# A change to a kernel

A Trainium2 kernel in raw Bass. Each change is traced through the code before it is run; then its result is given, and at the end why.

## The inputs

From the reference program:

~~~python
kernel_name = 'mk_perceiver_d2_seqx_r8_659c73'
~~~

The reference program's inputs, by name, type and shape:

~~~text
x: float32 [128, 32, 128]
ctx_1024: float32 [128, 257, 128]
L0_xattn_qkv_w: float32 [384, 128]
L0_xattn_kv_y_w: float32 [256, 128]
L0_xattn_proj_w: float32 [128, 128]
L0_xattn_proj_b: float32 [128]
L0_xattn_q_norm_w: float32 [8]
L0_xattn_k_norm_w: float32 [8]
L0_attn_Wq: float32 [128, 128]
L0_attn_bq: float32 [128]
L0_attn_Wk: float32 [128, 128]
L0_attn_bk: float32 [128]
L0_attn_Wv: float32 [128, 128]
L0_attn_bv: float32 [128]
L0_attn_Wp: float32 [128, 128]
L0_attn_bp: float32 [128]
L0_attn_lambda_q1: float32 [8, 1, 8]
L0_attn_lambda_k1: float32 [8, 1, 8]
L0_attn_lambda_q2: float32 [8, 1, 8]
L0_attn_lambda_k2: float32 [8, 1, 8]
L0_ffn_gate_w: float32 [64, 128]
L0_ffn_w_gate: float32 [64, 96, 128]
L0_ffn_w_up: float32 [64, 96, 128]
L0_ffn_w_down: float32 [64, 128, 96]
L1_xattn_W_qa: float32 [8, 128, 128]
L1_xattn_b_qa: float32 [8, 128]
L1_xattn_W_ka: float32 [8, 128, 128]
L1_xattn_b_ka: float32 [8, 128]
L1_xattn_W_va: float32 [8, 128, 128]
L1_xattn_b_va: float32 [8, 128]
L1_xattn_W_qt: float32 [8, 128, 128]
L1_xattn_b_qt: float32 [8, 128]
L1_xattn_W_kt: float32 [8, 128, 128]
L1_xattn_b_kt: float32 [8, 128]
L1_xattn_W_vt: float32 [8, 128, 128]
L1_xattn_b_vt: float32 [8, 128]
L1_xattn_W_o: float32 [8, 128, 128]
L1_xattn_b_o: float32 [8, 128]
L1_xattn_W_ffn: float32 [8, 128, 128]
L1_xattn_b_ffn: float32 [8, 128]
L1_xattn_gamma: float32 [8, 128]
L1_xattn_beta: float32 [8, 128]
L1_xattn_gating_factor: float32 [8]
L1_attn_Wq: float32 [128, 128]
L1_attn_bq: float32 [128]
L1_attn_Wk: float32 [128, 128]
L1_attn_bk: float32 [128]
L1_attn_Wv: float32 [128, 128]
L1_attn_bv: float32 [128]
L1_attn_Wo: float32 [128, 128]
L1_attn_bo: float32 [128]
L1_ffn_ln1_g: float32 [128]
L1_ffn_ln1_b: float32 [128]
L1_ffn_w_qkv: float32 [128, 384]
L1_ffn_b_qkv: float32 [384]
L1_ffn_w_o: float32 [128, 128]
L1_ffn_b_o: float32 [128]
L1_ffn_ln2_g: float32 [128]
L1_ffn_ln2_b: float32 [128]
L1_ffn_gate_w: float32 [128, 8]
L1_ffn_gate_b: float32 [8]
L1_ffn_W1: float32 [8, 128, 512]
L1_ffn_b1: float32 [8, 512]
L1_ffn_W2: float32 [8, 512, 128]
L1_ffn_b2: float32 [8, 128]
~~~

## The kernel

This version passes the check below. Parts that the changes do not touch are left out, as marked.

~~~python
import concourse.bass as bass
from concourse import mybir
from contextlib import ExitStack
from concourse.alu_op_type import AluOpType as ALU
FP32 = mybir.dt.float32
FP32R = mybir.dt.float32r
ACT = mybir.ActivationFunctionType
AX = mybir.AxisListType
P = 128
B, N, D = 128, 32, 128
M = 257
BT = P // N
TILES = B // BT
SLOTS = 4
MANY = 8
WIDE = 512
LN_EPS, RMS_EPS = 1e-5, 1e-6
SQUARES = ["x_q", "x_k", "x_v", "c_k", "c_v", "x_o",
# ... lines 19 to 21 left out
           "m_q", "m_k", "m_v", "m_o"]
COLS = ["x_qn", "x_kn", "a_bq", "a_bk",
        "y_bqa", "y_bqas", "y_bqt", "y_bqts", "y_bka", "y_bkas", "y_bkt", "y_bkts", "y_gamma", "y_beta",
# ... lines 25 to 31 stand in the diff
        if k == name:
            return at, w
        at += w
    raise KeyError(name)
def load_four(nc, eng, row, at, top):
    return nc.values_load_multi_w_load_instructions(row[:, at:at + 4], engines=(eng,), min_val=0, max_val=top,
                                                     skip_runtime_bounds_check_because="the table is clamped when it is made")[1]
class Signal:
    def __init__(self, sem, per=1, first=0):
        self.sem, self.per, self.first = sem, per, first
    def upto(self, tile, n=None):
        return tile * self.per + (self.per if n is None else n) + self.first
    def given(self, tile, n=None):
        value = self.upto(tile, n)
        return not isinstance(value, int) or value > 0
def bc(ap, shape):
    return ap.broadcast_to(list(shape))
def copy(pool, out, in_, one):
    for _ in in_.shape[2:]:
        one = one.unsqueeze(1)
    return pool.tensor_tensor(out, in_, bc(one, in_.shape), ALU.mult)
def signals(nc, prefix, names):
    out = {}
    for item in names.split():
        name, *more = item.split(":")
        out[name] = Signal(nc.alloc_semaphore(name=f"{prefix}_{name}"), *map(int, more))
    return out
def release(nc, *groups):
    nc.clear_and_free_semaphores([signal.sem for group in groups for signal in group])
    nc.all_engine_barrier()
# ... lines 62 to 71 left out
def moments(dve, S, buf, slots, i, src, n="", after=None, each=True):
# ... lines 73 to 79 left out
            dve.wait_ge(S["done"].sem, S["done"].upto(t - len(slots)))
# ... lines 81 to 83 left out
    for s, t in slots:
        ins = dve.bn_aggr(mean[:, s, :], stats[:, s, :])
    ins.then_inc(S["mean" + n].sem, 1)
def normalize(dve, S, buf, slots, i, src, dst, n=""):
    _, mean, rstd = buf
# ... lines 89 to 91 left out
                          ALU.mult).then_inc(S["normed" + n].sem, 1)
def self_attention(nc, sh, prefix, cfg):
    x, W, cols, rows = sh["x"], sh["W"], sh["cols"], sh["rows"]
    ident, own4, quad = sh["ident"], sh["own4"], sh["quad"]
# ... lines 96 to 105 left out
    def row(k):
        return rows[:, ROWS.index(cfg[k]), :]
    twice = cfg.get("twice")
    S = signals(nc, prefix, "stats mean log rstd normed stats2 mean2 log2 rstd2 normed2 xT_turned xT qk_made q k "
                "kbd q_zeroed v_made vbd scored maxed shifted p inv p_turned pT mixed scaled biased o "
                "o_turned oT projected with_bias done:1:4")
    r = cfg.get("route")
    if r:
        R = signals(nc, prefix + "r", "stats mean log rstd normed turned xT logits_made logits top cut marked shifted exped "
                    "masked ranked based val found slots carry carried kept total part den inv weighted same scaled "
                    f"share ready gate_in:{16 if r.first else 32} own_bias")
        E, TOP, RK = r.E, r.TOP, P + r.E
    with ExitStack() as ctx:
        def sb(name, *shape):
            return ctx.enter_context(nc.sbuf_tensor(f"{prefix}_{name}", [P, SLOTS, *shape], FP32))
# ... lines 121 to 123 left out
        xn, xT = sb("xn", D), sb("xT", D)
# ... lines 125 to 131 left out
        if r:
            def rb(name, *shape):
                return ctx.enter_context(nc.sbuf_tensor(f"{prefix}r_{name}", [P, SLOTS, *shape], FP32))
# ... lines 135 to 144 left out
        ps = ctx.enter_context(nc.psum_tensor(f"{prefix}_ps", [P, SLOTS, 2, WIDE], FP32))
        block = ctx.enter_context(nc.Block())
# ... lines 147 to 164 left out
        if r:
            @block.sync
            def _(sp):
# ... lines 168 to 173 stand in the diff
                slots, _, _ = pair_of(j)
                for s, t in slots:
                    pe.wait_ge(R["normed"].sem, R["normed"].upto(t))
                    if j + 2 < STEPS:
                        pe.wait_ge(S["vbd"].sem, S["vbd"].upto(t + SLOTS))
# ... lines 179 to 184 left out
                    pe.wait_ge(R["xT"].sem, R["xT"].upto(t))
# ... lines 186 to 202 left out
                    pe.wait_ge(S["normed"].sem, S["normed"].upto(t))
                    pe.transpose(ps[:, s, 0, 0:P], xn[:, s, :], ident).then_inc(S["xT_turned"].sem, 1)
            def queries_and_keys(slots):
                for s, t in slots:
                    pe.wait_ge(S["xT"].sem, S["xT"].upto(t))
# ... lines 208 to 212 left out
            def values(slots):
                for s, t in slots:
                    for b in range(BT):
                        for h in range(HG):
                            mm = pe.matmul(ps[h * N:(h + 1) * N, s, 0, b * D:(b + 1) * D],
                                           xT[:, s, b * N:(b + 1) * N], w("v"), start=True, stop=True)
                    mm.then_inc(S["v_made"].sem, 1)
# ... lines 220 to 305 left out
                    act.wait_ge(S["xT_turned"].sem, S["xT_turned"].upto(t))
# ... lines 307 to 310 left out
                        act.activation(xT[:, s, :], ps[:, s, 0, 0:P], ACT.Copy).then_inc(S["xT"].sem, 1)
# ... lines 312 to 320 left out
                        act.activation(r_xT[:, s, :], ps[:, s, 0, 0:P], ACT.Copy).then_inc(R["xT"].sem, 1)
                    else:
                        act.activation(r_xT[:, s, :], ps[:, s, 0, 0:P], ACT.Identity, bias=r.bias, scale=r.scale)\
                            .then_inc(R["xT"].sem, 1)
# ... lines 325 to 395 left out
        def _(pool):
# ... lines 397 to 408 left out
                                       ALU.add).then_inc(S["done"].sem, 1)
# ... lines 410 to 412 left out
            def step(j, place, prev=True, more=True):
                if prev:
                    residual(slots_of(j - 1, 1 - place))
                keys(slots_of(j + 1, 1 - place))
            def finish():
                residual(slots_of(STEPS - 2, 0))
# ... lines 419 to 428 stand in the diff
        def _(dve):
            if cfg.get("lambda"):
                lam = ctx.enter_context(nc.sbuf_tensor(f"{prefix}_lam", [P, 1], FP32))
# ... lines 432 to 435 left out
            dve.sem_inc(S["done"].sem, SLOTS)
            acc = sh["acc"]
# ... lines 438 to 449 left out
            def values(slots):
                for s, t in slots:
                    dve.wait_ge(S["v_made"].sem, S["v_made"].upto(t))
                    v = ps[:, s, 0, :].rearrange("p (b h d) -> p b h d", b=BT, h=H)
                    dve.tensor_tensor(vbd[:, s, :, :, 0:HD], v, bc(quad.unsqueeze(1).unsqueeze(3), (P, BT, H, HD)),
                                      ALU.mult).then_inc(S["vbd"].sem, 1)
# ... lines 456 to 489 left out
                    dve.wait_ge(S["done"].sem, S["done"].upto(t - SLOTS))
# ... lines 491 to 495 left out
                    dve.wait_ge(S["done"].sem, S["done"].upto(t))
# ... lines 497 to 514 left out
                    dve.memset(top[:, mine, TOP:8], LOWEST).then_inc(R["cut"].sem, 1)
                    dve.wait_ge(R["cut"].sem, R["cut"].upto(j))
# ... lines 517 to 528 left out
                    ins = dve.tensor_tensor(r.bases[:, t, :], ps[:, s, 0, RK:RK + E], sh["region"][:, 0:E], ALU.add)
# ... lines 530 to 575 left out
                    .then_inc(R["share"].sem, 1)
                dve.wait_ge(R["share"].sem, R["share"].upto(j))
# ... lines 578 to 580 left out
                    dve.tensor_tensor(res[:, t, :], res[:, t, :], y1[:, s, :], ALU.add).then_inc(S["done"].sem, 1)
            def start():
                if r:
                    dve.tensor_copy(r.upper[:, :], sh["upper"])
# ... lines 585 to 643 left out
    step = Signal(nc.alloc_semaphore(name="lambda_step"))
# ... lines 645 to 664 left out
    x, W, cols, rows = sh["x"], sh["W"], sh["cols"], sh["rows"]
    ident, quad, pick, batch, same8 = sh["ident"], sh["quad"], sh["pick"], sh["batch"], sh["same8"]
# ... lines 667 to 678 left out
    S = signals(nc, "x", f"k_made:{BT} k_squared:{BT} kss:{BT} k_log:{BT} k_root:{BT} k:{BT} v_made:{BT} v:{BT} "
                f"kx_in:{BT} scored:{BT} maxed:{UN} exped:{UN} kept:{UN} turned:{UN} pT:{UN} mixed:{BT} "
                "stats mean log rstd normed xT_turned xT qk_made qk_squared qk_kept qkss qk_log qk_root qkn own_q "
                "q_wide own_made own_kept vx px_turned pxT mixed_all inv maskinv last_scaled spread spread_last masked halved "
                "summed o_made o_parts oT projected with_bias done")
    ctx_in = [Signal(nc.alloc_semaphore(name=f"x_ctx_in{s}"), 16) for s in range(2)]
    with ExitStack() as ctx:
        def sb(name, *shape):
            return ctx.enter_context(nc.sbuf_tensor(f"x_{name}", [P, *shape], FP32))
# ... lines 688 to 691 left out
        xn, xT = sb("xn", D), sb("xT", D)
# ... lines 693 to 706 left out
        ps_x = ctx.enter_context(nc.psum_tensor("x_ps_x", [P, WIDE], FP32))
        ps_y = ctx.enter_context(nc.psum_tensor("x_ps_y", [P, WIDE], FP32))
        block = ctx.enter_context(nc.Block())
# ... lines 710 to 724 left out
        def _(sp):
            def load(t, s):
                if S["v_made"].given(t - 2):
                    sp.wait_ge(S["v_made"].sem, S["v_made"].upto(t - 2))
                sp.dma_start(ctxT[:, s, :, :], d["ctx"][:, bass.ds(t * BT, BT), :]).then_inc(ctx_in[s].sem, 16)
            load(0, 0)
            load(1, 1)
            sh["load_later"](sp)
            with sp.Fori(1, TILES // 2) as i:
                load(i * 2, 0)
                load(i * 2 + 1, 1)
            sp.wait_ge(sh["later"].sem, sh["later"].upto(0))
# ... lines 737 to 807 left out
            def values(t, s, b):
                pe.wait_ge(S["k_log"].sem, S["k_log"].upto(t, b + 1))
                for c in range(MC):
                    mm = pe.matmul(ps_y[:, c * D:(c + 1) * D], ctxT[:, s, b, c * P:(c + 1) * P], w("c_v"),
                                   start=True, stop=True)
                mm.then_inc(S["v_made"].sem, 1)
# ... lines 814 to 819 left out
                pe.wait_ge(S["normed"].sem, S["normed"].upto(t))
                pe.transpose(ps_x[:, 0:P], xn[:, :], ident).then_inc(S["xT_turned"].sem, 1)
            def own_qk(t):
                pe.wait_ge(S["xT"].sem, S["xT"].upto(t))
# ... lines 824 to 944 left out
                act.wait_ge(S["xT_turned"].sem, S["xT_turned"].upto(t))
                act.activation(xT[:, :], ps_x[:, 0:P], ACT.Copy).then_inc(S["xT"].sem, 1)
# ... lines 947 to 1011 left out
                copy(pool, pl[:, s, 2 * p:2 * p + 2, b:b + 1], prob[:, p, :, ML:M], sh["one"]).then_inc(S["kept"].sem, 1)
# ... lines 1013 to 1077 left out
                    .then_inc(S["done"].sem, 1)
# ... lines 1079 to 1155 left out
                    dve.wait_ge(S["normed"].sem, S["normed"].upto(t - 1))
# ... lines 1157 to 1163 left out
                    dve.wait_ge(S["xT_turned"].sem, S["xT_turned"].upto(t - 1))
                dst = xn[:, :] if isinstance(t, int) else xn[:, :].unsqueeze(1)
                dve.tensor_scalar(dst, tile_of(x, t), mean[:, 0:1], rstd[:, :], ALU.subtract, ALU.mult)\
                    .then_inc(S["normed"].sem, 1)
# ... lines 1168 to 1250 left out
    x, W, cols, rows = sh["x"], sh["W"], sh["cols"], sh["rows"]
    ident, quad, pick, acc = sh["ident"], sh["quad"], sh["pick"], sh["acc"]
# ... lines 1253 to 1261 left out
    S = signals(nc, "y", f"ka_made:{BT} kt_made:{BT} ka_parts:{BT} kt_parts:{BT} ka:{BT} kt:{BT} v_made:{BT} v:{BT} "
                f"scored:{UN} maxed:{UN} exped:{UN} kept:{UN} turned:{UN} pT:{UN} mixed:{UN} "
                "stats mean log rstd normed z_kept xT_turned xT q_made q_parts qa qt wide_a wide_t last_made "
                "vl_biased vl pl_turned plT mixed_all inv maskinv masked o_made oT projected with_bias done "
                "last_zeroed last_kept row_masks:3 w_rounded ctx_rounded:4 ctx_split:4 rope_in gate_in gate_exped gate:4 "
                "weighed summed gathered")
    rows_in = [Signal(nc.alloc_semaphore(name=f"y_rows_in{s}"), 16 * TOP1) for s in range(2)]
    ctx_in = [Signal(nc.alloc_semaphore(name=f"y_ctx_in{s}"), 16) for s in range(2)]
    with ExitStack() as ctx:
        def sb(name, *shape, p=P, dt=FP32):
            return ctx.enter_context(nc.sbuf_tensor(f"y_{name}", [p, *shape], dt))
# ... lines 1273 to 1315 left out
            def load(t, s):
                if S["v_made"].given(t - 2):
                    sp.wait_ge(S["v_made"].sem, S["v_made"].upto(t - 2))
                sp.dma_start(ctxT[:, s, :, :], d["ctx"][:, bass.ds(t * BT, BT), :]).then_inc(ctx_in[s].sem, 16)
# ... lines 1320 to 1400 left out
            def values(t, s, j):
                pe.wait_ge(S["kt_parts"].sem, S["kt_parts"].upto(t, j + 1))
                for c in range(MC):
                    mm = products(pe, ps_x[:, c * 2 * D:(c + 1) * 2 * D], ctx_parts(s, j, c * P, (c + 1) * P),
                                  w_parts("y_va", "y_vt"))
                mm.then_inc(S["v_made"].sem, 1)
# ... lines 1407 to 1895 left out
def feed_forward(nc, sh):
    x, acc, W, cols, rows = sh["x"], sh["acc"], sh["W"], sh["cols"], sh["rows"]
    g, b = COLS.index("y_gamma"), COLS.index("y_beta")
    S = signals(nc, "z", "stats mean log rstd normed turned xT made biased relued done:1:8")
    with ExitStack() as ctx:
        def sb(name, *shape):
            return ctx.enter_context(nc.sbuf_tensor(f"z_{name}", [P, MANY, *shape], FP32))
        stats, mean, rstd, logv = sb("stats", 6), sb("mean", 2), sb("rstd", 1), sb("logv", 1)
        xn, xT, y1, y2 = sb("xn", D), sb("xT", D), sb("y1", D), sb("y2", D)
        ps = ctx.enter_context(nc.psum_tensor("z_ps", [P, MANY, WIDE], FP32))
        block = ctx.enter_context(nc.Block())
        @block.tensor
        def _(pe):
            with pe.Fori(0, TILES // MANY) as i:
                slots = [(s, i * MANY + s) for s in range(MANY)]
                for s, t in slots:
                    pe.wait_ge(S["normed"].sem, S["normed"].upto(t))
                    pe.transpose(ps[:, s, 0:P], xn[:, s, :], sh["ident"]).then_inc(S["turned"].sem, 1)
                for s, t in slots:
                    pe.wait_ge(S["xT"].sem, S["xT"].upto(t))
                    pe.matmul(ps[:, s, P:2 * P], xT[:, s, :], W[:, SQUARES.index("y_f"), :], start=True, stop=True)\
                        .then_inc(S["made"].sem, 1)
# ... lines 1918 to 1931 left out
        def _(pool):
            with pool.Fori(0, TILES // MANY) as i:
                for s in range(MANY):
                    t = i * MANY + s
                    pool.wait_ge(S["relued"].sem, S["relued"].upto(t))
                    pool.tensor_tensor(x[:, bass.ds(t, 1), :], x[:, bass.ds(t, 1), :], y2[:, s:s + 1, :], ALU.add)\
                        .then_inc(S["done"].sem, 1)
        @block.vector
        def _(dve):
            dve.sem_inc(S["done"].sem, MANY)
            with dve.Fori(0, TILES // MANY) as i:
                slots = [(s, i * MANY + s) for s in range(MANY)]
                moments(dve, S, (stats, mean, rstd), slots, i, lambda s, t: acc[:, t, :])
                normalize(dve, S, (stats, mean, rstd), slots, i, lambda s, t: acc[:, t, :], lambda s, t: xn[:, s, :])
                for s, t in slots:
                    dve.wait_ge(S["made"].sem, S["made"].upto(t))
                    dve.tensor_tensor(y1[:, s, :], ps[:, s, P:2 * P], rows[:, ROWS.index("y_bf"), :], ALU.add)\
                        .then_inc(S["biased"].sem, 1)
    release(nc, S.values())
E1, F1, TOP1 = 64, 96, 8
E2, F2, TOP2 = 8, 512, 2
GROUP = 4
GROUPS = TILES // GROUP
LOWEST = -3e38
REGION = B * N + P
BLOCK = P
BLOCKS, BLOCKS2 = 320, 72
# ... lines 1959 to 1964 stand in the diff
            return ctx.enter_context(nc.sbuf_tensor(f"{prefix}_{name}", [p, *shape], dt))
        BF = mybir.dt.bfloat16
        self.prefix, self.E, self.TOP, self.BLOCKS, self.LATE, self.xs = prefix, E, TOP, BLOCKS, LATE, xs
# ... lines 1968 to 1974 stand in the diff
        self.masks, self.bases = sb("masks", TILES, E, dt=BF), sb("bases", TILES, E)
# ... lines 1976 to 1986 stand in the diff
    zeroed = [Signal(nc.alloc_semaphore(name=f"{prefix}_zeroed{q}"), 16) for q in range(2)]
    FIRST = E * 3 // 4
    step = Signal(nc.alloc_semaphore(name=f"{prefix}_step"))
    with ExitStack() as ctx:
        def sb(name, *shape, dt=FP32, p=P):
            return ctx.enter_context(nc.sbuf_tensor(f"{prefix}_{name}", [p, *shape], dt))
        BF = mybir.dt.bfloat16
        cnt, cmp, nb, nb_bf = sb("cnt", 1, p=E), sb("cmp", STARTS, p=E), sb("nb", 1, p=E), sb("nb_bf", P, dt=BF, p=E)
# ... lines 1995 to 2001 stand in the diff
        def _(pe):
            pe.matmul(ps[0:E, 0, 0:1], r.carry_bf[:, :], r.ones[:, 0:1], start=True, stop=True)
            pe.matmul(ps[0:1, 4, 0:E], r.ones[:, 0:1], r.carry_bf[:, :], start=True, stop=True)\
                .then_inc(S["counted"].sem, 1)
            pe.wait_ge(S["blocks"].sem, S["blocks"].upto(0))
            pe.matmul(ps[0:E, 1, 0:1], r.upper[0:E, 0:E], nb_bf[:, 0:1], start=True, stop=True)
            pe.matmul(ps[:, 5, 0:E], nb_bf[:, :], r.upper[0:E, 0:E], start=True, stop=True).then_inc(S["first"].sem, 1)
            pe.wait_ge(S["ends"].sem, S["ends"].upto(0))
            pe.matmul(ps[0:1, 2, 0:BLOCKS], r.ones[0:E, 0:1], ind[:, :], start=True, stop=True)
            pe.matmul(ps[0:1, 3, 0:BLOCKS], nb_bf[:, 0:1], ind[:, :], start=True, stop=True).then_inc(S["started"].sem, 1)
        @block.sync
        def _(sp):
            sp.wait_ge(S["zeros"].sem, S["zeros"].upto(0))
            sp.wait_ge(S["tails"].sem, S["tails"].upto(0))
# ... lines 2016 to 2022 stand in the diff
            act.wait_ge(S["zeros"].sem, S["zeros"].upto(0))
            act.wait_ge(S["tails"].sem, S["tails"].upto(0))
            for e in range(FIRST, E):
                at = act.value_load(tails[0:1, e:e + 1], min_val=e * REGION, max_val=e * REGION + B * N)
                act.dma_start(xs[bass.ds(at, BLOCK), :], zeros[:, :]).then_inc(zeroed[1].sem, 16)
# ... lines 2028 to 2037 stand in the diff
            dve.scalar_tensor_tensor(tails[:, :], ps[0:1, 4, 0:E], -1.0, sh["region"][0:1, 0:E], ALU.add, ALU.add)\
                .then_inc(S["tails"].sem, 1)
# ... lines 2040 to 2052 left out
            dve.tensor_scalar(line[:, 1, :], ps[0:1, 2, 0:BLOCKS], float(E - 1), None, ALU.min)
            dve.tensor_scalar(line[:, 2, :], ps[0:1, 2, 0:BLOCKS], float(E), None, ALU.is_lt)
            dve.tensor_tensor(line[:, 3, :], sh["blocks"][0:1, 0:BLOCKS], ps[0:1, 3, 0:BLOCKS], ALU.subtract).then_inc(step.sem, 1)
            dve.wait_ge(step.sem, step.upto(3))
# ... lines 2057 to 2064 stand in the diff
            dve.tensor_tensor(vals[:, :, :], r.bases[:, :, :], bc(shift[:, :].unsqueeze(1), (P, TILES, E)), ALU.add)\
                .then_inc(step.sem, 1)
            dve.wait_ge(step.sem, step.upto(6))
            dve.tensor_tensor(vals[:, :, :], vals[:, :, :], r.masks[:, :, :], ALU.mult).then_inc(step.sem, 1)
            dve.wait_ge(step.sem, step.upto(7))
            for t in range(TILES):
                ins = dve.max(tops[:, t, :], vals[:, t, :])
            ins.then_inc(step.sem, 1)
# ... lines 2073 to 2079 stand in the diff
            return ctx.enter_context(nc.sbuf_tensor(f"f_{name}", [p, *shape], dt))
        x, ident = sh["x"], sh["ident"]
        weights, tab = sb("weights", E1, 2 * F1 + D), r.tab
        xs, ys = d["xs"], d["ys"]
        held = Signal(nc.alloc_semaphore(name="f_weights_in"), 16)
        place_blocks(nc, sh, r, lambda act: act.dma_start(weights[:, :, :], d["w_one"]).then_inc(held.sem, 16))
        S = signals(nc, "fe", "xT_turned xT up_made silu hid h_turned hT down_made y_kept")
        x_in = [Signal(nc.alloc_semaphore(name=f"fe_x_in{s}"), 32) for s in range(RING)]
        y_out = [Signal(nc.alloc_semaphore(name=f"fe_y_out{s}"), 16) for s in range(RING)]
        with ExitStack() as inner:
            def sbi(name, *shape):
                return inner.enter_context(nc.sbuf_tensor(f"fe_{name}", [P, *shape], FP32))
            xg, yk = sbi("xg", RING, 2, D), sbi("yk", RING, 2, D)
            xT, hT = sbi("xT", 2, 2 * P), sbi("hT", 2, 2 * P)
            act_g, hid = sbi("act", 2, 2, F1), sbi("hid", 2, 2, F1)
            ps_x = inner.enter_context(nc.psum_tensor("fe_ps_x", [P, 2, WIDE], FP32))
# ... lines 2096 to 2102 left out
            def _(sp):
                at = {}
                def load(j):
                    s = j % RING
                    if j >= RING:
                        sp.wait_ge(S["xT_turned"].sem, S["xT_turned"].upto(j - RING))
                    if j % 2 == 0:
                        at[j], at[j + 1] = (lambda v: (v[0:2], v[2:4]))(
                            load_four(nc, mybir.EngineType.SP, tab[0:1, 0, :], 2 * j, E1 * REGION - BLOCK))
                    for c in range(2):
                        sp.dma_start(xg[:, s, c, :], xs[bass.ds(at[j][c], BLOCK), :]).then_inc(x_in[s].sem, 16)
# ... lines 2114 to 2168 left out
            def _(act):
# ... lines 2170 to 2182 left out
                def store(j):
                    s = j % RING
                    act.wait_ge(S["y_kept"].sem, S["y_kept"].upto(j))
                    act.dma_start(ys[j * 2 * BLOCK:(j + 1) * 2 * BLOCK, :].rearrange("(c p) d -> p c d", p=P),
                                  yk[:, s, :, :]).then_inc(y_out[s].sem, 16)
# ... lines 2188 to 2199 left out
            def _(dve):
# ... lines 2201 to 2213 left out
                def keep_y(j):
# ... lines 2215 to 2218 left out
                    dve.tensor_copy(yk[:, s, :, :], halves(ps_y, b, D)).then_inc(S["y_kept"].sem, 1)
                for j in range(-3, PAIRS):
                    if j + 3 < PAIRS:
                        keep_xT(j + 3)
                    if 0 <= j + 2 < PAIRS:
                        hidden(j + 2)
# ... lines 2225 to 2230 stand in the diff
    xs, ys = d["xs2"], d["ys2"]
# ... lines 2232 to 2253 stand in the diff
            block = inner.enter_context(nc.Block())
            @block.sync
            def _(sp):
                for j in range(BLOCKS2):
# ... lines 2258 to 2265 stand in the diff
                expert = {}
                def find(j):
                    expert[j // 4] = load_four(nc, mybir.EngineType.PE, tab[0:1, 1, :], j, E2 - 1)
                def turn_x(j):
                    b, s = j % 2, j % RING
# ... lines 2271 to 2277 stand in the diff
                    if j >= 2:
                        pe.wait_ge(S["up_kept"].sem, S["up_kept"].upto(j - 2))
                    pe.matmul(ps_u[:, b, :], xT[:, b, :], w1[:, bass.ds(expert[j // 4][j % 4], 1), :], start=True, stop=True)\
                        .then_inc(S["up_made"].sem, 1)
# ... lines 2282 to 2311 left out
            def _(act):
# ... lines 2313 to 2320 left out
                def relu(j):
                    b = j % 2
                    act.wait_ge(S["h_turned"].sem, S["h_turned"].upto(j))
                    if j >= 2:
# ... lines 2325 to 2350 stand in the diff
                        expert[j // 4] = load_four(nc, mybir.EngineType.DVE, tab[0:1, 1, :], j, E2 - 1)
                    dve.wait_ge(S["up_made"].sem, S["up_made"].upto(j))
                    if j >= 2:
                        dve.wait_ge(S["h_turned"].sem, S["h_turned"].upto(j - 2))
# ... lines 2355 to 2357 left out
                def keep_y(j):
                    b, s = j % 2, j % RING
                    dve.wait_ge(S["down_made"].sem, S["down_made"].upto(j))
                    if j >= RING:
                        dve.wait_ge(y_out[s].sem, y_out[s].upto(j // RING - 1))
                    dve.tensor_tensor(yk[:, s:s + 1, :], ps_y[:, b:b + 1, 0:D], b2[:, bass.ds(expert[j // 4][j % 4], 1), :], ALU.add)\
                        .then_inc(S["y_kept"].sem, 1)
                dve.wait_ge(held.sem, held.upto(0))
                for j in range(-2, BLOCKS2):
# ... lines 2367 to 2402 stand in the diff
                    sp.dma_start(table[:, n * RUN:(n + 1) * RUN, :], acc[:, n * RUN:(n + 1) * RUN, :])\
                        .then_inc(stored.sem, 16)
                sp.wait_ge(stored.sem, stored.upto(TILES // RUN - 1))
    release(nc, S.values(), rows_in, [stored])
# ... lines 2407 to 2411 left out
def perceiver(nc, d, out, phases="xafybme"):
    with ExitStack() as ctx:
        def sb(name, shape):
            return ctx.enter_context(nc.sbuf_tensor(name, shape, FP32))
        sh = {}
        x = sb("x", [P, TILES, D])
        W = sb("W", [P, len(SQUARES), D])
        cols = sb("cols", [P, len(COLS)])
        rows = sb("rows", [P, len(ROWS), D])
        consts = sb("consts", [P, sum(CONSTS.values())])
        lam_in, lam_prod, lam_sum = sb("lam_in", [P, 256]), sb("lam_prod", [P, 128]), sb("lam_sum", [P, 32])
        sh.update(x=x, W=W, cols=cols, rows=rows, lam_in=lam_in[:, :], lam_prod=lam_prod[:, :],
                  lam_sum=lam_sum[:, :], acc=sb("acc", [P, TILES, D]), w8=sb("w8", [P, TILES, TOP1]),
                  idy=ctx.enter_context(nc.sbuf_tensor("idy", [P, TILES, TOP1], mybir.dt.uint32)))
        sh["lambda_capped"] = Signal(nc.alloc_semaphore(name="lambda_capped"))
        sh["lambda_exped"] = Signal(nc.alloc_semaphore(name="lambda_exped"))
        for k in CONSTS:
            at, n = const_offset(k)
# ... lines 2430 to 2442 left out
            def _(sp):
                sp.dma_start(x[:, :, :], d["x"].rearrange("(t p) d -> p t d", p=P)).then_inc(loaded, 16)
                sp.dma_start(W[:, 0:first, :], d["squares"][:, 0:first, :]).then_inc(loaded, 16)
                sp.dma_start(cols[:, :], d["cols"]).then_inc(loaded, 16)
                sp.dma_start(consts[:, :], d["consts"]).then_inc(loaded, 16)
                sp.dma_start(rows[:, 0:1, :], d["rows"][0:1, :].partition_broadcast(P)).then_inc(loaded, 16)
                sp.wait_ge(loaded, 80)
            @block.vector
            def _(dve):
                dve.memset(eps[:, 0:1], LN_EPS)
                dve.memset(eps[:, 1:2], RMS_EPS)
            @block.scalar
            def _(act):
                act.preload_act_table_set("natural_log_exp_and_others")
        if "x" in phases:
            cross_attention_one(nc, sh, d)
        with ExitStack() as routed:
            r = Routing(nc, routed, sh, d, "f", E1, TOP1, BLOCKS, 4, d["xs"], sh["acc"], d["gate_one"], None,
                        share=sh["w8"], idy=sh["idy"])
# ... lines 2462 to 2466 left out
        if "b" in phases:
            self_attention(nc, sh, "b", B_CFG)
        with ExitStack() as routed:
# ... lines 2470 to 2475 stand in the diff
    return w.reshape((w.shape[0] // 2, 2) + w.shape[1:])[:, ::-1].reshape(w.shape)
def _constants():
    import numpy as np
    p = np.arange(P)
    c = {
# ... lines 2481 to 2489 left out
        "pick": p[:, None] % N == np.arange(N)[None, :],
        "one": np.ones((P, 1)),
        "upper": p[:, None] < p[None, :],
        "region": np.tile(np.arange(E1) * REGION + 1, (P, 1)),
# ... lines 2494 to 2499 stand in the diff
    inv = 1.0 / 10000.0 ** (np.arange(0, hd, 2, dtype=np.float32) / np.float32(hd))
    angle = np.arange(M, dtype=np.float32)[None, :] * inv.astype(np.float32)[p % hd % 8][:, None]
    sign = np.where(p % 2 == 0, -1.0, 1.0)[:, None]
    rope = np.stack([np.cos(angle), np.sin(angle) * sign], axis=1).astype(np.float32)
    return np.concatenate([c[k].astype(np.float32) for k in CONSTS], axis=1), rope
def _layout(i):
# ... lines 2506 to 2529 left out
    row = {"x_bo": i["L0_xattn_proj_b"], "a_bv": i["L0_attn_bv"], "a_bo": i["L0_attn_bp"],
# ... lines 2531 to 2549 left out
def kernel(**inputs):
    import concourse.bacc as _bacc
    from concourse.bass_utils import run_bass_kernel_spmd as _run
    nc = _bacc.Bacc("TRN2", target_bir_lowering=False, num_devices=1)
    arrays = _layout(inputs)
# ... lines 2555 to 2562 stand in the diff
    r = _run(nc, [{k + "_dram": v for k, v in arrays.items()}], core_ids=[0])
    return r.results[0]["out"].reshape(B, N, D)
~~~

## The check

Each version is built for the chip and then run in the instruction-level simulator with its race detector on. The run must end, and the outputs must be finite and agree with the reference within bounds. A version can fail by a data race, a semaphore race, a deadlock, NaN or inf, wrong values, a read of memory that it has not written, or a refusal by the build. The simulator fills memory that was never written with NaN and refuses most reads of bytes that still belong to an earlier tile.

## Change 1, to the kernel above

~~~diff
--- before.py
+++ after.py
@@ -25,7 +25,7 @@
         "b_bq", "b_bk", "m_bq", "m_bk", "m_g1", "m_b1", "m_g2", "m_b2"]
 ROWS = ["x_bo", "a_bv", "a_bo", "y_bva", "y_bvt", "y_bo", "y_bf", "b_bv", "b_bo", "m_bv", "m_bo"]
 CONSTS = {"ident": 128, "same8": 128, "head8": 16, "head16": 8, "head8s": 16, "head16q": 4, "quad": 16, "own4": 4, "own4s": 4,
-          "pick": 32, "batch": 4, "iota": 8, "one": 1, "upper": 128, "region": 64, "starts": 32, "blocks": 320}
+          "pick": 32, "batch": 4, "iota": 8, "one": 1, "upper": 128, "region": 64, "starts": 32, "blocks": 320, "places": 65}
 def const_offset(name):
     at = 0
     for k, w in CONSTS.items():
@@ -168,6 +168,8 @@
                 sp.dma_start(r.gate_w[:, :], r.gate_w_from).then_inc(R["gate_in"].sem, 16)
                 if not r.first:
                     sp.dma_start(r.gate_b[:, :], r.gate_b_from.partition_broadcast(P)).then_inc(R["gate_in"].sem, 16)
+                if r.load:
+                    r.load(sp)
         @block.tensor
         def _(pe):
             def route_logits(j):
@@ -419,10 +421,11 @@
                 residual(slots_of(STEPS - 1, 1))
             if r:
                 pool.memset(qT[:, :, :, :], 0.0).then_inc(S["q_zeroed"].sem, 1)
+                r.number(pool, sh)
                 for j in range(STEPS - r.LATE):
                     pool.wait_ge(R["slots"].sem, R["slots"].upto(j))
                     for t in (j * PAIR, j * PAIR + 1):
-                        r.scatter(pool, t)
+                        r.scatter(pool, t, sh)
                 return
             run(pool, start, step, finish)
         @block.vector
@@ -1959,6 +1962,7 @@
 PAIRS = BLOCKS // 2
 STARTS = B * N // BLOCK
 RING = 8
+LONG = D + 4
 class Routing:
     def __init__(self, nc, ctx, sh, d, prefix, E, TOP, BLOCKS, LATE, xs, normed, gate_w, gate_b, share=None, idy=None, scale=None, bias=None):
         def sb(name, *shape, dt=FP32, p=P):
@@ -1968,7 +1972,12 @@
         self.first, self.scale, self.bias = scale is None, scale, bias
         self.gate_w_from, self.gate_b_from = gate_w, gate_b
         self.gate_w, self.gate_b = sb("gate_w", E), sb("gate_b", E)
-        self.normed = sb("rows", TILES, D) if normed is None else normed
+        self.normed, self.copies, self.width = normed, None, D
+        if normed is None:
+            rows, self.copies, self.width = sb("rows", TILES, LONG), sb("copies", SLOTS, LONG), LONG
+            self.rows, self.normed = rows, rows[:, :, 0:D]
+            self.copied = Signal(nc.alloc_semaphore(name=f"{prefix}_copied"))
+            self.sent = [Signal(nc.alloc_semaphore(name=f"{prefix}_sent{c}"), 16) for c in range(SLOTS)]
         self.idx = sb("idx", TILES, 8, dt=mybir.dt.uint32)
         self.idy = sb("idy", TILES, 8, dt=mybir.dt.uint32) if idy is None else idy
         self.share = sb("share", TILES, TOP) if share is None else share
@@ -1976,11 +1985,35 @@
         self.carry, self.carry_bf = sb("carry", E), sb("carry_bf", E, dt=BF)
         self.upper, self.ones = sb("upper", P, dt=BF), sb("ones", P, dt=BF)
         self.tab = sb("tab", 2, BLOCKS, dt=mybir.dt.int32, p=1)
+        self.weights, self.load = None, None
         self.scattered = Signal(nc.alloc_semaphore(name=f"{prefix}_scattered"), 16)
-    def scatter(self, pool, t):
-        for k in range(self.TOP):
+    def number(self, pool, sh):
+        if self.copies is not None:
+            copy(pool, self.rows[:, :, D:LONG], bc(sh["places"][:, 0:TILES].unsqueeze(2), (P, TILES, LONG - D)), sh["one"])
+    def scatter(self, pool, t, sh):
+        def send(k, row, done):
             pool.indirect_dma_start(out=self.xs, out_offset=bass.IndirectOffsetOnAxis(ap=self.idx[:, t, k:k + 1], axis=0),
-                                    in_=self.normed[:, t, :], in_offset=None).then_inc(self.scattered.sem, 16)
+                                    in_=row, in_offset=None).then_inc(done.sem, 16)
+        if self.copies is None:
+            for k in range(self.TOP):
+                send(k, self.normed[:, t, :], self.scattered)
+            return
+        c = t % SLOTS
+        if t >= SLOTS:
+            pool.wait_ge(self.sent[c].sem, self.sent[c].upto(t // SLOTS - 1))
+        copy(pool, self.copies[:, c:c + 1, 0:D], self.normed[:, t:t + 1, :], sh["one"])
+        copy(pool, self.copies[:, c:c + 1, D:LONG], bc(sh["places"][:, TILES + t:TILES + t + 1].unsqueeze(2), (P, 1, LONG - D)),
+             sh["one"]).then_inc(self.copied.sem, 1)
+        pool.wait_ge(self.copied.sem, self.copied.upto(t))
+        send(0, self.rows[:, t, :], self.scattered)
+        send(1, self.copies[:, c, :], self.sent[c])
+    def all_sent(self, pool):
+        if self.copies is None:
+            pool.wait_ge(self.scattered.sem, self.scattered.upto(TILES * self.TOP - 1))
+            return
+        pool.wait_ge(self.scattered.sem, self.scattered.upto(TILES - 1))
+        for c in range(SLOTS):
+            pool.wait_ge(self.sent[c].sem, self.sent[c].upto(TILES // SLOTS - 1))
 def place_blocks(nc, sh, r, load):
     prefix, E, TOP, BLOCKS, xs, tab, idy = r.prefix, r.E, r.TOP, r.BLOCKS, r.xs, r.tab, r.idy
     S = signals(nc, prefix, "zeros tails counted cmp blocks first ends started table")
@@ -1995,7 +2028,7 @@
         shift, vals, tops = sb("shift", E), sb("vals", TILES, E), sb("tops", TILES, 8)
         last, ind = sb("last", 1, p=E), sb("ind", BLOCKS, dt=BF, p=E)
         line = sb("line", 4, BLOCKS, p=1)
-        tails, zeros = sb("tails", E, dt=mybir.dt.int32, p=1), sb("zeros", D)
+        tails, zeros = sb("tails", E, dt=mybir.dt.int32, p=1), sb("zeros", r.width)
         ps = ctx.enter_context(nc.psum_tensor(f"{prefix}_ps", [P, MANY, WIDE], FP32))
         block = ctx.enter_context(nc.Block())
         @block.tensor
@@ -2016,7 +2049,9 @@
             for e in range(FIRST):
                 at = sp.value_load(tails[0:1, e:e + 1], min_val=e * REGION, max_val=e * REGION + B * N)
                 sp.dma_start(xs[bass.ds(at, BLOCK), :], zeros[:, :]).then_inc(zeroed[0].sem, 16)
-            sp.wait_ge(zeroed[0].sem, zeroed[0].upto(FIRST - 1))
+            if r.copies is not None:
+                sp.dma_start(xs[E * REGION:E * REGION + BLOCK, :], zeros[:, :]).then_inc(zeroed[0].sem, 16)
+            sp.wait_ge(zeroed[0].sem, zeroed[0].upto(FIRST if r.copies is not None else FIRST - 1))
         @block.scalar
         def _(act):
             load(act)
@@ -2028,10 +2063,13 @@
             act.wait_ge(zeroed[1].sem, zeroed[1].upto(E - FIRST - 1))
         @block.gpsimd
         def _(pool):
-            pool.memset(zeros[:, :], 0.0).then_inc(S["zeros"].sem, 1)
+            ins = pool.memset(zeros[:, 0:D], 0.0)
+            if r.copies is not None:
+                ins = copy(pool, zeros[:, D:LONG], bc(sh["places"][:, 64:65], (P, LONG - D)), sh["one"])
+            ins.then_inc(S["zeros"].sem, 1)
             for t in range(TILES - 2 * r.LATE, TILES):
-                r.scatter(pool, t)
-            pool.wait_ge(r.scattered.sem, r.scattered.upto(TILES * TOP - 1))
+                r.scatter(pool, t, sh)
+            r.all_sent(pool)
         @block.vector
         def _(dve):
             dve.wait_ge(S["counted"].sem, S["counted"].upto(0))
@@ -2057,8 +2095,15 @@
             dve.scalar_tensor_tensor(line[:, 0, :], line[:, 3, :], float(BLOCK), line[:, 0, :], ALU.mult, ALU.add)\
                 .then_inc(step.sem, 1)
             dve.wait_ge(step.sem, step.upto(4))
+            dve.tensor_copy(tab[:, 1, :], line[:, 1, :])
+            if r.copies is not None:
+                dve.scalar_tensor_tensor(line[:, 3, :], line[:, 0, :], float(-E * REGION), line[:, 2, :], ALU.add, ALU.mult)\
+                    .then_inc(step.sem, 1)
+                dve.wait_ge(step.sem, step.upto(5))
+                dve.tensor_scalar(tab[:, 0, :], line[:, 3, :], float(E * REGION), None, ALU.add).then_inc(S["table"].sem, 1)
+                dve.wait_ge(S["table"].sem, S["table"].upto(0))
+                return
             dve.tensor_tensor(tab[:, 0, :], line[:, 0, :], line[:, 2, :], ALU.mult)
-            dve.tensor_copy(tab[:, 1, :], line[:, 1, :])
             dve.scalar_tensor_tensor(shift[:, :], ps[:, 5, 0:E], float(BLOCK), sh["region"][:, 0:E], ALU.mult, ALU.subtract)\
                 .then_inc(step.sem, 1)
             dve.wait_ge(step.sem, step.upto(5))
@@ -2073,7 +2118,7 @@
             dve.wait_ge(step.sem, step.upto(8))
             dve.tensor_copy(idy[:, :, :], tops[:, :, :]).then_inc(S["table"].sem, 1)
             dve.wait_ge(S["table"].sem, S["table"].upto(0))
-    release(nc, S.values(), zeroed, [r.scattered, step])
+    release(nc, S.values(), zeroed, [r.scattered, step], [r.copied, *r.sent] if r.copies is not None else [])
 def experts_one(nc, sh, d, r):
     with ExitStack() as ctx:
         def sb(name, *shape, dt=FP32, p=P):
@@ -2225,6 +2270,17 @@
                     if j >= 0:
                         keep_y(j)
         release(nc, S.values(), x_in, y_out, [held])
+def expert_weights(nc, ctx, d, r):
+    def sb(name, *shape):
+        return ctx.enter_context(nc.sbuf_tensor(f"g_{name}", [P, *shape], FP32))
+    w1, w2, b1, b2 = sb("w1", E2, F2), sb("w2", E2, F2 // P, D), sb("b1", E2, F2), sb("b2", E2, D)
+    held = Signal(nc.alloc_semaphore(name="g_weights_in"), 64)
+    def load(sp):
+        sp.dma_start(w1[:, :, :], d["w1"]).then_inc(held.sem, 16)
+        sp.dma_start(w2[:, :, :, :], d["w2"]).then_inc(held.sem, 16)
+        sp.dma_start(b1[:, :, :], d["b1"].partition_broadcast(P)).then_inc(held.sem, 16)
+        sp.dma_start(b2[:, :, :], d["b2"].partition_broadcast(P)).then_inc(held.sem, 16)
+    r.weights, r.load = (w1, w2, b1, b2, held), load
 def experts_two(nc, sh, d, out, r):
     K = F2 // P
     x, acc, ident, cols = sh["x"], sh["acc"], sh["ident"], sh["cols"]
@@ -2232,22 +2288,17 @@
     with ExitStack() as ctx:
         def sb(name, *shape, dt=FP32, p=P):
             return ctx.enter_context(nc.sbuf_tensor(f"g_{name}", [p, *shape], dt))
-        share, idy, tab = r.share, r.idy, r.tab
-        w1, w2, b1, b2 = sb("w1", E2, F2), sb("w2", E2, K, D), sb("b1", E2, F2), sb("b2", E2, D)
-        held = Signal(nc.alloc_semaphore(name="g_weights_in"), 64)
-        def load(act):
-            act.dma_start(w1[:, :, :], d["w1"]).then_inc(held.sem, 16)
-            act.dma_start(w2[:, :, :, :], d["w2"]).then_inc(held.sem, 16)
-            act.dma_start(b1[:, :, :], d["b1"].partition_broadcast(P)).then_inc(held.sem, 16)
-            act.dma_start(b2[:, :, :], d["b2"].partition_broadcast(P)).then_inc(held.sem, 16)
-        place_blocks(nc, sh, r, load)
-        S = signals(nc, "ge", "xT_turned xT up_made up_kept h_turned hid down_made y_kept")
+        share, tab = r.share, r.tab
+        w1, w2, b1, b2, held = r.weights
+        place_blocks(nc, sh, r, lambda act: None)
+        S = signals(nc, "ge", "xT_turned xT up_made up_kept h_turned hid down_made y_kept placed")
         x_in = [Signal(nc.alloc_semaphore(name=f"ge_x_in{s}"), 16) for s in range(RING)]
         y_out = [Signal(nc.alloc_semaphore(name=f"ge_y_out{s}"), 16) for s in range(RING)]
         with ExitStack() as inner:
             def sbi(name, *shape):
                 return inner.enter_context(nc.sbuf_tensor(f"ge_{name}", [P, *shape], FP32))
-            xg, yk = sbi("xg", RING, D), sbi("yk", RING, D)
+            xg, yk = sbi("xg", RING, LONG), sbi("yk", RING, D)
+            place = inner.enter_context(nc.sbuf_tensor("ge_place", [P, RING], mybir.dt.uint32))
             xT, up_s, hid = sbi("xT", 2, P), sbi("up", 2, K, P), sbi("hid", 2, K, P)
             ps_x, ps_u, ps_h, ps_y = (inner.enter_context(nc.psum_tensor(f"ge_ps_{n}", [P, 2, WIDE], FP32))
                                       for n in ("x", "u", "h", "y"))
@@ -2258,8 +2309,9 @@
                     s = j % RING
                     if j >= RING:
                         sp.wait_ge(S["xT_turned"].sem, S["xT_turned"].upto(j - RING))
+                        sp.wait_ge(S["placed"].sem, S["placed"].upto(j - RING))
                     if j % 4 == 0:
-                        at = load_four(nc, mybir.EngineType.SP, tab[0:1, 0, :], j, E2 * REGION - BLOCK)
+                        at = load_four(nc, mybir.EngineType.SP, tab[0:1, 0, :], j, E2 * REGION)
                     sp.dma_start(xg[:, s, :], xs[bass.ds(at[j % 4], BLOCK), :]).then_inc(x_in[s].sem, 16)
             @block.tensor
             def _(pe):
@@ -2271,7 +2323,7 @@
                     pe.wait_ge(x_in[s].sem, x_in[s].upto(j // RING))
                     if j >= 2:
                         pe.wait_ge(S["xT"].sem, S["xT"].upto(j - 2))
-                    pe.transpose(ps_x[:, b, 0:P], xg[:, s, :], ident).then_inc(S["xT_turned"].sem, 1)
+                    pe.transpose(ps_x[:, b, 0:P], xg[:, s, 0:D], ident).then_inc(S["xT_turned"].sem, 1)
                 def up(j):
                     b = j % 2
                     pe.wait_ge(S["xT"].sem, S["xT"].upto(j))
@@ -2325,26 +2377,31 @@
                         act.wait_ge(S["down_made"].sem, S["down_made"].upto(j - 2))
                     act.activation(hid[:, b, :, :], ps_h[:, b, :].rearrange("p (k n) -> p k n", k=K), ACT.Relu)\
                         .then_inc(S["hid"].sem, 1)
-                def store(j):
-                    s = j % RING
-                    act.wait_ge(S["y_kept"].sem, S["y_kept"].upto(j))
-                    act.dma_start(ys[j * BLOCK:(j + 1) * BLOCK, :], yk[:, s, :]).then_inc(y_out[s].sem, 16)
                 for j in range(-3, BLOCKS2):
                     if j + 3 < BLOCKS2:
                         keep_xT(j + 3)
                     if 0 <= j + 1 < BLOCKS2:
                         relu(j + 1)
-                    if j >= 1:
-                        store(j - 1)
-                store(BLOCKS2 - 1)
-                for s in range(RING):
-                    act.wait_ge(y_out[s].sem, y_out[s].upto(BLOCKS2 // RING - 1))
             @block.gpsimd
             def _(pool):
                 pool.tensor_tensor(acc[:, :, :], acc[:, :, :], x[:, :, :], ALU.add)
+                for j in range(BLOCKS2):
+                    s = j % RING
+                    pool.wait_ge(S["placed"].sem, S["placed"].upto(j))
+                    pool.wait_ge(S["y_kept"].sem, S["y_kept"].upto(j))
+                    pool.indirect_dma_start(out=ys, out_offset=bass.IndirectOffsetOnAxis(ap=place[:, s:s + 1], axis=0),
+                                            in_=yk[:, s, :], in_offset=None).then_inc(y_out[s].sem, 16)
+                for s in range(RING):
+                    pool.wait_ge(y_out[s].sem, y_out[s].upto(BLOCKS2 // RING - 1))
             @block.vector
             def _(dve):
                 expert = {}
+                def keep_place(j):
+                    s = j % RING
+                    dve.wait_ge(x_in[s].sem, x_in[s].upto(j // RING))
+                    if j >= RING:
+                        dve.wait_ge(y_out[s].sem, y_out[s].upto(j // RING - 1))
+                    dve.tensor_copy(place[:, s:s + 1], xg[:, s, D:D + 1]).then_inc(S["placed"].sem, 1)
                 def keep_up(j):
                     b = j % 2
                     if j % 4 == 0:
@@ -2367,36 +2424,38 @@
                     if j + 2 < BLOCKS2:
                         keep_up(j + 2)
                     if j >= 0:
+                        keep_place(j)
                         keep_y(j)
         release(nc, S.values(), x_in, y_out, [held])
         S = signals(nc, "gg", "halved added")
-        SLOT, RUN = 8, 4
-        rows_in = [Signal(nc.alloc_semaphore(name=f"gg_rows_in{s}"), 16 * TOP2) for s in range(SLOT)]
+        RUN = 4
+        rows_in = [Signal(nc.alloc_semaphore(name=f"gg_rows_in{k}"), 16) for k in range(TOP2)]
         stored = Signal(nc.alloc_semaphore(name="gg_stored"), 16)
-        picked = sb("picked", SLOT, TOP2, D)
+        picked = sb("picked", TOP2, TILES, D)
+        parts = ys[0:TOP2 * B * N, :].rearrange("(k t p) d -> p k t d", k=TOP2, p=P)
         with nc.Block() as block:
-            @block.gpsimd
-            def _(pool):
-                for t in range(TILES):
-                    s = t % SLOT
-                    if t >= SLOT:
-                        pool.wait_ge(S["added"].sem, S["added"].upto(t - SLOT))
-                    for k in range(TOP2):
-                        pool.indirect_dma_start(out=picked[:, s, k, :], out_offset=None, in_=ys,
-                                                in_offset=bass.IndirectOffsetOnAxis(ap=idy[:, t, k:k + 1], axis=0))\
-                            .then_inc(rows_in[s].sem, 16)
+            @block.scalar
+            def _(act):
+                for n in range(TILES // RUN):
+                    act.dma_start(picked[:, 1, n * RUN:(n + 1) * RUN, :], parts[:, 1, n * RUN:(n + 1) * RUN, :])\
+                        .then_inc(rows_in[1].sem, 16)
             @block.vector
             def _(dve):
                 for t in range(TILES):
-                    s = t % SLOT
-                    dve.wait_ge(rows_in[s].sem, rows_in[s].upto(t // SLOT))
-                    dve.scalar_tensor_tensor(acc[:, t, :], picked[:, s, 0, :], share[:, t, 0:1], acc[:, t, :], ALU.mult,
+                    if t % RUN == 0:
+                        dve.wait_ge(rows_in[0].sem, rows_in[0].upto(t // RUN))
+                    dve.scalar_tensor_tensor(acc[:, t, :], picked[:, 0, t, :], share[:, t, 0:1], acc[:, t, :], ALU.mult,
                                              ALU.add).then_inc(S["halved"].sem, 1)
+                    if t % RUN == 0:
+                        dve.wait_ge(rows_in[1].sem, rows_in[1].upto(t // RUN))
                     dve.wait_ge(S["halved"].sem, S["halved"].upto(t))
-                    dve.scalar_tensor_tensor(acc[:, t, :], picked[:, s, 1, :], share[:, t, 1:2], acc[:, t, :], ALU.mult,
+                    dve.scalar_tensor_tensor(acc[:, t, :], picked[:, 1, t, :], share[:, t, 1:2], acc[:, t, :], ALU.mult,
                                              ALU.add).then_inc(S["added"].sem, 1)
             @block.sync
             def _(sp):
+                for n in range(TILES // RUN):
+                    sp.dma_start(picked[:, 0, n * RUN:(n + 1) * RUN, :], parts[:, 0, n * RUN:(n + 1) * RUN, :])\
+                        .then_inc(rows_in[0].sem, 16)
                 table = out.rearrange("(t p) d -> p t d", p=P)
                 for n in range(TILES // RUN):
                     sp.wait_ge(S["added"].sem, S["added"].upto((n + 1) * RUN - 1))
@@ -2470,6 +2529,7 @@
             g, b = COLS.index("m_g2"), COLS.index("m_b2")
             r = Routing(nc, routed, sh, d, "g", E2, TOP2, BLOCKS2, 1, d["xs2"], None, d["gate_two"], d["gate_b"],
                         scale=cols[:, g:g + 1], bias=cols[:, b:b + 1])
+            expert_weights(nc, routed, d, r)
             self_attention(nc, sh, "m", dict(M_CFG, route=r))
             experts_two(nc, sh, d, out, r)
 def _swap(w):
@@ -2494,6 +2554,7 @@
         "starts": np.tile(np.arange(STARTS) * BLOCK, (P, 1)),
         "blocks": np.tile(np.arange(BLOCKS), (P, 1)),
         "iota": np.tile(np.arange(E2), (P, 1)),
+        "places": p[:, None] + P * np.arange(65)[None, :],
         "batch": p[:, None] // N == np.arange(BT)[None, :],
     }
     hd = 16
@@ -2555,8 +2616,8 @@
     d = {k: nc.dram_tensor(k + "_dram", v.shape, mybir.dt.from_np(v.dtype), kind="ExternalInput").ap()
          for k, v in arrays.items()}
     d["xs"] = nc.dram_tensor("f_xs", (E1 * REGION, D), FP32, kind="Internal").ap()
-    d["xs2"] = nc.dram_tensor("g_xs", (E2 * REGION, D), FP32, kind="Internal").ap()
-    d["ys2"] = nc.dram_tensor("g_ys", (BLOCKS2 * BLOCK, D), FP32, kind="Internal").ap()
+    d["xs2"] = nc.dram_tensor("g_xs", (E2 * REGION + BLOCK, LONG), FP32, kind="Internal").ap()
+    d["ys2"] = nc.dram_tensor("g_ys", (TOP2 * B * N + P, D), FP32, kind="Internal").ap()
     d["ys"] = nc.dram_tensor("f_ys", (BLOCKS * BLOCK, D), FP32, kind="Internal").ap()
     out = nc.dram_tensor("out", (B * N, D), FP32, kind="ExternalOutput").ap()
     perceiver(nc, d, out)
~~~

### Trace

1. The diff in order:
 - `CONSTS` gains `"places": 65`.
 - The sync block of `self_attention` calls `r.load(sp)`.
 - The Pool block calls `r.number(pool, sh)` and `r.scatter(pool, t, sh)`.
 - `LONG = D + 4`. `Routing` gets `rows` [P, 32, 132], `copies` [P, 4, 132], and semaphores `copied` and `sent[0..3]`.
 - `scatter` is rewritten; `all_sent` and `number` are new.
 - `place_blocks`: `zeros` has width `r.width`, one extra zero DMA goes to row E*REGION, and the DVE returns early.
 - The expert weights move to `expert_weights`, whose `held` is 64.
 - `experts_two`: `xg` is LONG wide, with a new `place` tile and `placed` signal. The `ys` store becomes a Pool indirect scatter.
 - The final gather becomes plain loads into `picked` [P, 2, 32, 128], on `rows_in[0]` (SP) and `rows_in[1]` (Activation).
 - `xs2` gets 128 more rows and width 132; `ys2` gets 2*4096+128 rows.

2. Are the place numbers right? Column c of `places` holds p + 128c. Copy 0 of tile t carries p + 128t, in 0..4095. Copy 1 uses column 32+t, so 4096..8191. Column 64 gives 8192+p, up to 8319, and `ys2` has 8320 rows. All are exact in fp32. `consts` is sized from `sum(CONSTS.values())`, so the new columns are loaded with the rest.

3. Are the shapes in `copy` legal? `number` passes [P, 32, 4], so `one` is unsqueezed once and broadcast. `zeros[:, D:LONG]` is [P, 4], with no unsqueeze. All operands are SBUF fp32, which GpSimd may access.

4. Can the scatter read unwritten or overwritten bytes? `number` writes columns 128..131 on Pool with no increment. In `scatter` the second copy increments `copied`, and `pool.wait_ge(self.copied.sem, self.copied.upto(t))` stands before both sends. Each core takes Pool instructions in order and completion needs all eight, so the earlier copies on the same partitions are done. Columns 0..127 are covered by the wait on `slots`, or by the block boundary for tiles 30 and 31.
 Slot reuse: t=4 waits `sent[0]` for 16; t=31 waits `sent[3]` for 7*16=112. One DMA per `sent[c]` is in flight at a time. `all_sent` asks 512 on `scattered` and 128 on each `sent`: 32 and 8 DMAs of 16. Closed.

5. `zeros`: the memset fills 0:128 and the copy fills 128:132; the last increments `zeros`. SP then issues FIRST=6 tail DMAs plus one more, and `zeroed[0].upto(6)` is 112 = 7*16. The extra block starts at 33792; the last tail can end at 7*4224+4096+128 = 33792. No overlap.

6. The DVE early return: five `step` increments precede `step.upto(4)`; the new one makes six and `step.upto(5)` is 6. `line[:, 3, :]` was last read by the instruction that step 4 covers. An unused block has `line[:, 2, :]` = 0 and so gets 33792, within the new `load_four` maximum and the 33920 rows of `xs2`. A used block keeps its address.

7. Weights: `held` gets four DMAs of 16 and is waited at 64 by `dve.wait_ge(held.sem, held.upto(0))`; the PE wait is in omitted lines. The weights add 52 KiB during attention m. The sizes of the attention tiles are left out, so that total cannot be formed.

8. Expert loop: `keep_place(j)` waits for `x_in[s]`, and from j=8 for `y_out[s]`, before rewriting `place`. SP's load of j waits `xT_turned` and `placed` for j-8. Pool waits `placed` and `y_kept`. At j=0 neither DVE call needs `y_out`; at j=8 it needs the DMA of j=0, which depends only on earlier DVE work. At j=71, slot 7, it needs 8*16=128. No cycle. `y_out[s]` has one DMA in flight per slot.

9. Do scatters to `ys` collide? Rows with real tokens have distinct places. Padding rows of different blocks all carry 8192+q, so two blocks in flight can write the same dump rows with nothing ordering them. Within one block the q are distinct. Nobody reads those rows: `parts` takes `ys[0:TOP2 * B * N, :]`. This is a possible unordered write pair in DRAM, harmless to values. Whether it is recorded depends on the routing and on how indirect addresses are tracked; the printed lines do not settle that.

10. The final gather. Pool waits every `y_out` for 9*16=144 and the release barrier follows, so `ys` has landed. SP then issues, with no wait between them, `sp.dma_start(picked[:, 0, n * RUN:(n + 1) * RUN, :], ...)` for n=0..7, each with `.then_inc(rows_in[0].sem, 16)`. Activation does the same on `rows_in[1]`. So eight DMAs are in flight on one semaphore.
 The DVE waits for intermediate values: t=0 `rows_in[0].upto(0)` = 16, t=4 32, t=16 80, t=28 128. Does 16 mean that DMA 0 has landed? The Trainium skill's DMA page says a DMA's 16 comes from up to 16 engines that finish independently, that completion is not FIFO per issuing engine, and that with two in-flight DMAs on one semaphore an intermediate wait can pass before the earlier DMA has landed. It asks for one semaphore per in-flight slot.
 Here increments from DMAs 0 and 1 can together make 16 while part of `picked[:, 0, 0:4, :]` is still missing. Only the last wait, 128, is sound.

11. Does anything else order those loads? Between SP's eight `dma_start` calls there is no wait; `S["added"]` is waited on only afterwards, for the output stores. The Activation loop has no wait at all. The removed code had `rows_in[s]` per slot, with `added` gating reuse, so its counts could be met only by the two DMAs of that slot together. That protection is gone. The rest of the printed code either uses a semaphore per slot (`x_in`, `y_out`, `ctx_in`) or waits for the full total (`loaded`, `zeroed`, `held`, `stored`, `scattered`).

12. Weighing. The ambiguous waits on `rows_in[0]` and `rows_in[1]` exist on every schedule: the first wait of 16 can be met by different increments. That is a semaphore race, and the read of `picked` is consequently unordered. The dump-row writes of step 9 come earlier in time but are only possible as a report. Routing, tables and expert-loop counts close. The forecast is a semaphore race at the `rows_in` waits, with the dump rows as the second candidate.

Verdict before the run: it fails with a semaphore race (chance of passing: 13 in 100).

### Result

The version failed with a data race.

~~~text
RaceCondition: Single-core race (core 0)
WRITE(g_ys) without proper synchronization with prior op WRITE(g_ys) that updates ge_y_out4 to 16, but this WRITE only waited on ge_y_out4 >= 0 since its last clear or decrement (480 increments before that are not counted). Both are SDMA packets (numbered per (queue, engine) ring, over the whole run, in the order their producers registered them): prior is packet #580 on SWDGE queue 0 (qPoolDynamic) engine 9; current is packet #585 on SWDGE queue 0 (qPoolDynamic) engine 8: different SDMA engines of one queue, and nothing but a waited semaphore orders packets across engines. Remedy: wait the ear [cut]
Prior Instruction I-40138 :  PL DMACopy out=[dt.float32@g_ys_set:[[128, 8320], [1, 128]]] in=[dt.float32@ge_yk_set+512:[[1024, 128], [1, 128]], dt.uint32@ge_place_set+4:[[8, 128], [1, 1]], R[Pool_last_index_40136]] queue=qPoolDynamic mode=Copy oob_is_err=True cce_op=AluOpType.bypass single_packet=False ant_dge_precooked=False  update:S[ge_y_out4]+=16
Current Instruction I-40163 :  PL DMACopy out=[dt.float32@g_ys_set:[[128, 8320], [1, 128]]] in=[dt.float32@ge_yk_set+128:[[1024, 128], [1, 128]], dt.uint32@ge_place_set+1:[[8, 128], [1, 1]], R[Pool_last_index_40161]] queue=qPoolDynamic mode=Copy oob_is_err=True cce_op=AluOpType.bypass single_packet=False ant_dge_precooked=False  update:S[ge_y_out1]+=16
~~~

## Trying a fix

Step 9 found it. Prior is the `ge_y_out4` scatter, current the `ge_y_out1` one, likely blocks 4 and 9; engines 9 and 8 share dump rows of `g_ys`. Pool must wait for each preceding scatter. Step 10's shared `rows_in` counts need one semaphore per load.

~~~diff
--- before.py
+++ after.py
@@ -2388,4 +2388,7 @@
                 for j in range(BLOCKS2):
                     s = j % RING
+                    if j >= 1:
+                        before = y_out[(j - 1) % RING]
+                        pool.wait_ge(before.sem, before.upto((j - 1) // RING))
                     pool.wait_ge(S["placed"].sem, S["placed"].upto(j))
                     pool.wait_ge(S["y_kept"].sem, S["y_kept"].upto(j))
@@ -2430,5 +2433,6 @@
         S = signals(nc, "gg", "halved added")
         RUN = 4
-        rows_in = [Signal(nc.alloc_semaphore(name=f"gg_rows_in{k}"), 16) for k in range(TOP2)]
+        RUNS = TILES // RUN
+        rows_in = [Signal(nc.alloc_semaphore(name=f"gg_rows_in{n}"), 16) for n in range(TOP2 * RUNS)]
         stored = Signal(nc.alloc_semaphore(name="gg_stored"), 16)
         picked = sb("picked", TOP2, TILES, D)
@@ -2439,14 +2443,14 @@
                 for n in range(TILES // RUN):
                     act.dma_start(picked[:, 1, n * RUN:(n + 1) * RUN, :], parts[:, 1, n * RUN:(n + 1) * RUN, :])\
-                        .then_inc(rows_in[1].sem, 16)
+                        .then_inc(rows_in[RUNS + n].sem, 16)
             @block.vector
             def _(dve):
                 for t in range(TILES):
                     if t % RUN == 0:
-                        dve.wait_ge(rows_in[0].sem, rows_in[0].upto(t // RUN))
+                        dve.wait_ge(rows_in[t // RUN].sem, rows_in[t // RUN].upto(0))
                     dve.scalar_tensor_tensor(acc[:, t, :], picked[:, 0, t, :], share[:, t, 0:1], acc[:, t, :], ALU.mult,
                                              ALU.add).then_inc(S["halved"].sem, 1)
                     if t % RUN == 0:
-                        dve.wait_ge(rows_in[1].sem, rows_in[1].upto(t // RUN))
+                        dve.wait_ge(rows_in[RUNS + t // RUN].sem, rows_in[RUNS + t // RUN].upto(0))
                     dve.wait_ge(S["halved"].sem, S["halved"].upto(t))
                     dve.scalar_tensor_tensor(acc[:, t, :], picked[:, 1, t, :], share[:, t, 1:2], acc[:, t, :], ALU.mult,
@@ -2456,5 +2460,5 @@
                 for n in range(TILES // RUN):
                     sp.dma_start(picked[:, 0, n * RUN:(n + 1) * RUN, :], parts[:, 0, n * RUN:(n + 1) * RUN, :])\
-                        .then_inc(rows_in[0].sem, 16)
+                        .then_inc(rows_in[n].sem, 16)
                 table = out.rearrange("(t p) d -> p t d", p=P)
                 for n in range(TILES // RUN):
~~~

Each scatter now starts after the preceding one has landed, so dump rows are never in flight twice. The wait needs only an earlier Pool DMA, hence no cycle, and the next increment of that slot comes after it. Sixteen load semaphores each count one DMA; 25 expert-loop semaphores are freed before them, and `release` takes the longer list. A later hidden fault is the remaining risk, and a smaller one. Chance of passing: 87 in 100.

The patched version passed the check.

The pass confirms that the patched version has no unordered dump-row writes that the check can see; it was not run on a chip. The patch cures the fault but adds more order than needed: every scatter waits for the preceding one, even where all rows are distinct, so no two scatters overlap. The separate `rows_in` semaphores passed only along with it; no run tested them alone.

## Why change 1 failed

The rule comes from the message: "nothing but a waited semaphore orders packets across engines". Before the change no order was needed: each block was stored to its own rows, `ys[j * BLOCK:(j + 1) * BLOCK, :]`, so two blocks in flight could not meet. The message prints no row numbers; that the shared rows are dump rows follows from the place numbers, which differ for all real rows (steps 2 and 9).

For this pair only the checker objects: both are plain writes, and the one printed reader, `parts`, stops at `ys[0:TOP2 * B * N, :]`.

The trace in hindsight. Step 9 left the colliding rows open with "depends on the routing", and step 12 ranked them second. Arithmetic settles the routing: 72*128 = 9216 scattered rows hold 8192 token copies (4096 tokens, two each), so 1024 padding rows share 128 names on every run. Close collisions follow too: with blocks packed by expert, either two unused blocks stand side by side, or 71 blocks are used with 896 padding rows. That needs all eight last blocks partial (at most 127 each), the final one next to the unused block. The wait of step 8 orders only blocks eight or more apart. "Harmless to values" does not exempt a write pair: the check fails a version by any data race.

The forecast fault, in steps 10 and 11, stands by the DMA page's warning on shared semaphores and could harm a chip. The failing run stopped at the scatters, and the patched version gives each load its own semaphore, so no run shows the checker's verdict on it.

To carry over. When padding rows of an indirect scatter are sent to dump rows, count padding rows against dump rows and check which earlier scatters the slot wait orders. Dump rows shared by blocks in flight fail the race check even if nobody reads them.
